# A change to a kernel

A Trainium2 kernel in raw Bass for eight cores. Each change is traced through the code before it is run; then its result is given, and at the end why.

## The inputs

From the reference program:

~~~python
kernel_name = 'mk_prb_d2_jaxref_r8_9e3bfd'
~~~

The reference program's inputs, by name, type and shape, before any split over the cores:

~~~text
L0_attn_x: float32 [2, 1024, 512]
L0_attn_Wq: float32 [512, 16, 32]
L0_attn_bq: float32 [16, 32]
L0_attn_Wk: float32 [512, 16, 8]
L0_attn_bk: float32 [16, 8]
L0_attn_Wv: float32 [512, 16, 8]
L0_attn_bv: float32 [16, 8]
L0_ffn_W: float32 [512, 512]
L0_ffn_b: float32 [512]
L0_ffn_A: float32 [64, 512]
L0_ffn_B: float32 [512, 64]
L0_ffn_gate_w: float32 [4, 512]
L0_ffn_gate_b: float32 [4]
L1_attn_wq: float32 [512, 512]
L1_attn_wk: float32 [512, 512]
L1_attn_wv: float32 [512, 512]
L1_attn_wo: float32 [512, 512]
L1_ffn_A: float32 [4, 16, 512]
L1_ffn_B: float32 [4, 512, 16]
L1_ffn_Wr: float32 [4, 512]
~~~

## The kernel

This version passes the check below. Parts that the changes do not touch are left out, as marked.

~~~python
from contextlib import ExitStack
import concourse.bass as bass
import concourse.mybir as mybir
import numpy as np
F32 = mybir.dt.float32
F32R = mybir.dt.float32r
BF16 = mybir.dt.bfloat16
ALU = mybir.AluOpType
ACT = mybir.ActivationFunctionType
AX = mybir.AxisListType
CORES = 8
P = 128
EMB = 512
CH = EMB // P
BATCH, SEQ = 2, 1024
SHARE = CORES // BATCH
T = SEQ // P
OWN = (0, T // 2)
NQT = len(OWN)
QS = NQT * P
HEADS = 32
HD = EMB // HEADS
HKV = HEADS // 4
REP = HEADS // HKV
NQ = HD * HKV
# ... lines 26 to 29 left out
NEXP, LORA_R = 4, 16
R1 = NEXP * LORA_R
LORA_SCALE = 16.0 / LORA_R ** 0.5
EPS = 1e-5
SM_SCALE = 1.0 / HD ** 0.5
# ... lines 35 to 45 stand in the diff
PIECES = [(h, qt, kh) for qt, kh in ((0, 0), (1, 0), (1, 1)) for h in range(HG)]
SECOND = 2 * HG
def others_before(kb):
    return kb % (T // 2) - (kb % (T // 2) > OWN[0])
def first_query(kb):
    return kb // (T // 2) * P + (0 if kb in OWN else others_before(kb) * P // (SHARE - 1) // 2 * 2)
def masked_to(kb):
    return kb // (T // 2) * P + (P if kb in OWN else min(P, ((others_before(kb) + 1) * P + 1) // (SHARE - 1) + 1))
def after(eng, sem, n):
    if n > 0:
        eng.wait_ge(sem, n)
# ... lines 57 to 64 stand in the diff
    return 16 * 2 * (1 + sum(buffer_of(n) == buffer_of(job) for n in range(job)))
def attention_plan():
    ahead = [("S", u, n) for qt in range(NQT) for u in range(NSTK) for n in range(qt * HG, (qt + 1) * HG)][:EARLY]
    queue = [("S", u, n) for u in range(GROUPS) for n in range(len(PIECES)) if ("S", u, n) not in ahead]
    for u in range(GROUPS):
        at = queue.index(("S", u, len(PIECES) - 1)) + 1
# ... lines 71 to 74 left out
    for x in range(GROUPS * T):
        u, kb = divmod(x, T)
# ... lines 77 to 96 left out
DONE_C = CH - 1
# ... lines 98 to 102 left out
S_RING, X_RING, P_RING = 3, 2, 4
TAIL = S_AT[("TURN", 0)]
def s_bank(k):
    return k % S_RING if k < TAIL else 0
EARLY_AT = (0, 5, EARLY - 5)
SECOND_EARLY = 2
def build(nc, x_d, wq0_d, w0r_d, biases_d, wff_d, lb0_d, wq_d, wk_d, wv_d, wo_d, w1m_d, lb1_d,
          cos_d, sin_d, mask_d, out_d):
    ctx = ExitStack()
    with ctx:
        def sb(name, shape, dt=F32):
# ... lines 114 to 121 stand in the diff
        lb0 = sb("lb0", [R0 + 1, EMB])
        lb1 = sb("lb1", [R1, EMB])
        biases = sb("biases", [P, 3 * NQ + NG0 + EMB])
        bias0, gate_b, raw_bq = biases[:, 0:3 * NQ], biases[:, 3 * NQ:3 * NQ + NG0], biases[:, 3 * NQ + NG0:]
        cos_t = sb("cos_t", [P, T, GF])
# ... lines 127 to 133 stand in the diff
        neg_half = sb("neg_half", [P, 1])
        lowest = sb("lowest", [P, NG0])
# ... lines 136 to 147 left out
        mx0, sm0, rc0 = sb("mx0", [P, HD]), sb("sm0", [P, HD]), sb("rc0", [P, HD])
        rmask = sb("rmask", [P, NG0 - 1])
        midm = sb("midm", [P, R0 + 1])
# ... lines 151 to 165 stand in the diff
            po_s = later.enter_context(nc.sbuf_tensor("po_s", [P, QS], F32))
            on = later.enter_context(nc.sbuf_tensor("on", [P, NQT, HEADS, HD], F32))
# ... lines 168 to 174 stand in the diff
            pass
        wq_p = [sb("wq_hi", [P, CH, EMB], F32R), sb("wq_lo", [P, CH, EMB], F32R)]
        with ExitStack() as early:
            w0_p = [early.enter_context(nc.sbuf_tensor(f"w0_{n}", [P, CH, W0], F32R)) for n in ("hi", "lo")]
            wff_p = [early.enter_context(nc.sbuf_tensor(f"wff_{n}", [P, CH, EMB], F32R)) for n in ("hi", "lo")]
# ... lines 180 to 187 stand in the diff
            on_p = [later.enter_context(nc.sbuf_tensor(f"on_{n}", [P, NQT, CH, P], F32R)) for n in ("hi", "lo")]
            midc_t = later.enter_context(nc.sbuf_tensor("midc_t", [R1, NQT, P], F32))
# ... lines 190 to 202 stand in the diff
        b_tr1, b_p1, b_p2, b_tr2, b_k, b_v, b_kt, b_own = (ps[:, n, :] for n in range(8))
        po = ps[:, 7, 0:QS]
        high_ps = ps[:, 3:7, :].bitcast(F32R)
        lg0, pmax = b_p1[:, 3 * NQ + R0:W0], b_p1[:, W0:W0 + NG0]
        sc_p = b_own[:, 0:HD * HD].rearrange("p (d e) -> p d e", d=HD)
# ... lines 208 to 210 left out
        names = """memz consts bias_in lb0_in wk_in wv_in wq_in wo_in tab_in stair_in
            wq_sum w0_r wff_r wk_r wv_r wq_r wq_ps wq_done wo_r wo_low stair_r
            stat1 agg1 var1 rstd1 nmr1 xn1_r t1_full xn1h_r t1_sub xn1l_r
# ... lines 214 to 222 stand in the diff
        wff_in = [sem(f"wff_in{c}") for c in range(CH)]
        w0_in = [sem(f"w0_in{c}") for c in range(CH)]
        x_in = [sem(f"x_in{t}") for t in range(T)]
        parts_out = [sem(f"parts_out{n}") for n in range(3)]
        first_in = [sem(f"first_in{n}") for n in range(NSTK)]
        tile1_in = [sem(f"tile1_in{n}") for n in range(NSTK)]
        second_in = [sem(f"second_in{n}") for n in range(NSTK)]
        shift_in = [sem(f"shift_in{n}") for n in range(NSTK)]
        x_t = x_d.rearrange("(t p) e -> t p e", p=P)
        rows = "(c p) e -> p c e"
        block = ctx.enter_context(nc.Block())
        @block.sync
        def _(sp):
            sp.dma_start(xs[:, 0, :], x_t[0]).then_inc(x_in[0], 16)
# ... lines 237 to 251 left out
            sp.dma_start(raws[0][:, :, :], wq_d.rearrange(rows, p=P)).then_inc(S["wq_in"], 16)
            sp.dma_start(xs[:, 4, :], x_t[4]).then_inc(x_in[4], 16)
            sp.dma_start(cos_t[:, :, :], cos_d.rearrange("(t p) d -> p t d", p=P)).then_inc(S["tab_in"], 16)
            sp.dma_start(sin_t[:, :, :], sin_d.rearrange("(t p) d -> p t d", p=P)).then_inc(S["tab_in"], 16)
            sp.dma_start(w1m[:, :, :], w1m_d.rearrange(rows, p=P)).then_inc(S["tab_in"], 16)
            sp.dma_start(lb1[:, :], lb1_d).then_inc(S["tab_in"], 16)
            sp.wait_ge(S["wv_r"], 1 + CH)
            sp.dma_start(stair_f[:, :], mask_d).then_inc(S["stair_in"], 16)
            for t in range(5, T):
                sp.dma_start(xs[:, t, :], x_t[t]).then_inc(x_in[t], 16)
            def write_parts(n):
                t, qk = JOBS[n]
                sp.wait_ge(S["low_r"], n + 1)
# ... lines 265 to 285 stand in the diff
                load_keys(u, 0, SEQ, first_in[u % NSTK])
# ... lines 287 to 295 stand in the diff
            for n in range(len(JOBS)):
                write_parts(n)
                if n == JOBS.index((T // 2 - 1, "k")):
                    written(n - 1, n)
                    sp.wait_ge(S["wq_r"], 1)
                    sp.wait_ge(S["wq_done"], CH)
# ... lines 302 to 307 stand in the diff
                    written(JOBS.index((OWN[1], "q")))
                    for u in range(SECOND_EARLY):
                        load_queries(u, P, QS, tile1_in[u])
            written(*range(len(JOBS) - 3, len(JOBS)))
# ... lines 312 to 315 left out
            for e in PLAN:
                if e[0] == "SHIFT":
# ... lines 318 to 321 left out
                    if e[1] == 1:
                        sp.wait_ge(S["v_full"], T)
                        sp.dma_start(wo_raw[:, :, :], wo_d.rearrange(rows, p=P)).then_inc(S["wo_in"], 16)
                elif e[0] == "X" and e[2] == T - 1 and e[1] + NSTK < GROUPS:
                    load_again(e[1] + NSTK)
            for i in range(NQT):
                sp.wait_ge(S["y_r"], i + 1)
                sp.dma_start(out_d[i * P:(i + 1) * P, :], outs[:, i, :]).then_inc(S["y_out"], 16)
            sp.wait_ge(S["y_out"], 16 * NQT)
        @block.gpsimd
        def _(pool):
# ... lines 333 to 338 stand in the diff
            g.memset(midm[:, R0:R0 + 1], 1.0).then_inc(S["consts"], 1)
            pool.wait_ge(S["memz"], 3)
            for m in (ident, identb):
                g.affine_select(out=m[:, :], in_=m[:, :], compare_op=ALU.not_equal, fill=1.0, base=0,
                                pattern=[[-1, P]], channel_multiplier=1).then_inc(S["consts"], 1)
            g.affine_select(out=below[:, :, :], in_=below[:, :, :], compare_op=ALU.is_ge, fill=1.0, base=0,
                            pattern=[[-1, NEXP], [1, NEXP]], channel_multiplier=0).then_inc(S["consts"], 1)
            pool.wait_ge(S["consts"], 6)
            def rstd_of(t, n):
                pool.wait_ge(S[f"var{n}"], t + 1)
                after(pool, S[f"xn{n}_r"], t - 1)
                slot = stat_slot(t, n)
# ... lines 351 to 371 stand in the diff
                h = HD // 2
                pool.wait_ge(S["qkv_r"], t + 1)
                after(pool, S["sc_r"], 2 * t)
                d = half * h
                g.tensor_tensor(prod_qk[:, d:d + h], q[:, d:d + h].unsqueeze(2).broadcast_to([P, h, HD, HKV]),
                                k.unsqueeze(1).broadcast_to([P, h, HD, HKV]), ALU.mult).then_inc(S["prod_r"], 1)
# ... lines 378 to 391 left out
            for t in range(T):
# ... lines 393 to 405 left out
                elif 2 <= t < T - 2:
                    rstd_of(t + 2, 1)
# ... lines 408 to 420 stand in the diff
                    pool.wait_ge(S["x_read"], n + 1)
                    diag = probs[:, n % P_RING, :, OWN.index(kb) * P:(OWN.index(kb) + 1) * P]
                    g.affine_select(out=diag, in_=diag, compare_op=ALU.is_ge, fill=0.0, base=0,
                                    pattern=[[0, HG], [1, P]], channel_multiplier=-1).then_inc(S["sel_r"], 1)
                elif e[1] == 2 and kb % 4 in (1, 2):
# ... lines 426 to 429 left out
        def _(pe):
            te = nc.tensor
            def project(bank, xt, w, done, between={}, stop=True):
                n = bank.shape[-1]
                pairs = [(c, 0, k) for c in range(CH) for k in range(2)] + [(c, 1, 0) for c in range(CH)]
                for i, (c, a, k) in enumerate(pairs):
# ... lines 436 to 439 left out
                    last = te.matmul(bank, xt[a][:, c, :], w[k][:, c, 0:n], start=(i == 0),
                                     stop=(stop and i == len(pairs) - 1))
                last.then_inc(S[done[0]], 1)
            def turn(bank, src, done):
                for c in range(CH):
                    last = te.matmul(bank[:, c * P:(c + 1) * P], src[:, c * P:(c + 1) * P], ident[:, :],
                                     start=(c == 0), stop=(c == CH - 1), is_transpose=True)
                last.then_inc(S[done], 1)
            def take_off(bank, negative, high, done):
                te.matmul(bank.rearrange("p (c n) -> p c n", c=CH), negative[:, :], high, start=False, stop=True,
                          skip_group_check=True).then_inc(S[done], 1)
# ... lines 451 to 464 left out
            def project_k(r, between={}):
                if r == 0:
                    pe.wait_ge(S["wk_r"], 1 + CH)
                pe.wait_ge(S["xn2h_r"], r + 1)
                if r == T - 1:
                    pe.wait_ge(S["x1_r"], T)
                else:
                    after(pe, S["roped_r"], JOBS.index((r - 1, "k")) + 1 if r else 0)
                project(b_own if r == T - 1 else b_k, xn2_pair(r), wk_p, ("k_full", "xn2l_r", r + 1), between)
            def project_v(r, between={}):
                if r == 0:
                    pe.wait_ge(S["wv_r"], 1 + CH)
                    pe.wait_ge(S["wq_done"], CH - 1)
                after(pe, S["v_r"], r)
                project(b_v, xn2_pair(r), wv_p, ("v_full", "xn2l_r", r + 1), between)
            def turn2(r):
                pe.wait_ge(S["xn2_r"], r + 1)
                after(pe, S["xn2l_r"], r)
                if r == 0:
                    pe.wait_ge(S["wv_r"], 1 + CH)
                if r - 1 in OWN:
                    pe.wait_ge(S["roped_r"], JOBS.index((r - 1, "q")) + 1)
                turn(b_tr2, xn2, "t2_full")
            def sub2(r):
                pe.wait_ge(S["xn2h_r"], r + 1)
                take_off(b_tr2, negr, xn2_pair(r)[0][:, :, :], "t2_sub")
            def bank_of(n):
                return b_tr2 if n == len(JOBS) - 1 else b_kt
            def turn_job(n):
                pe.wait_ge(S["roped_r"], n + 1)
                if n == len(JOBS) - 1:
                    pe.wait_ge(S["xn2l_r"], T)
                else:
# ... lines 498 to 506 stand in the diff
                def turn_mid():
                    pe.wait_ge(S["midm_r"], t + 1)
                    te.matmul(b_tr1[0:R0 + 1, 0:P], midm[:, :], ident[:, :], is_transpose=True, start=True,
                              stop=True).then_inc(S["tmid_full"], 1)
                after(pe, S["x1a_r"], t)
                if t == 0:
                    between = {2 * c: lambda c=c: pe.wait_ge(wff_low, c + 1) for c in range(CH)}
                    between[11] = turn_mid
                    pe.wait_ge(S["lb0_in"], 16)
                else:
# ... lines 517 to 524 stand in the diff
                pe.wait_ge(S["midt_r"], t + 1)
                te.matmul(b_p2, mid_t[:, :], lb0[:, :], start=False, stop=True).then_inc(S["p2_full"], 1)
                if t + 1 < T:
                    sub1(t + 1)
# ... lines 529 to 546 stand in the diff
                        pe.wait_ge(S["wq_r"], 1)
                        pe.wait_ge(S["wq_done"], CH)
                        pe.wait_ge(S["tab_in"], 16 * 4)
                    pe.wait_ge(S["xn2l_r"], r + 1)
                    project(b_tr2, xn2_p, wq_p, ("q_full", "xn2l_r", r + 1))
                    after(pe, S["low_r"], jobs[-1] + 1 if jobs else 0)
                    for c in range(CH):
                        for a in range(2):
# ... lines 555 to 561 stand in the diff
            for t in range(T):
                step(t)
            def s_free(e):
                after(pe, S["s_read"], S_AT[e] - S_RING + 1 if S_AT[e] < TAIL else S_AT[e])
                return ps[:, s_bank(S_AT[e]), :]
# ... lines 567 to 584 stand in the diff
            def scores(u, kb):
# ... lines 586 to 605 stand in the diff
                                         start=False, stop=True, skip_group_check=True)
                last.then_inc(S["x_full"], 1)
            def weighted(u, kb):
                n = X_AT[("X", u, kb)]
                if kb in OWN:
                    pe.wait_ge(S["sel_r"], u * NQT + OWN.index(kb) + 1)
                pe.wait_ge(S["x_read"], n + 1)
                if kb == 0:
# ... lines 614 to 620 stand in the diff
                pe.wait_ge(S["po_r"], u + 1)
                bank = s_free(("OUT", u))
                for i in range(NQT):
                    last = te.transpose(bank[:, i * P:(i + 1) * P], po_s[:, i * P:(i + 1) * P], ident[:, :])
                last.then_inc(S["s_full"], 1)
            def turn_done(i):
                if i == 0:
                    pe.wait_ge(S["mid1_r"], NQT)
                bank = s_free(("TURN", i))
# ... lines 630 to 639 left out
            def project_done(i, n):
                bank = ps[:, 1 + i, :]
# ... lines 642 to 647 left out
                if n == 2 * DONE_C + 1:
                    pe.wait_ge(S["s_read"], S_AT[("TURN", i)] + 1)
# ... lines 650 to 652 left out
            def early_pieces(n):
                for _ in range(n):
                    score_piece(*next(early)[1:])
            def piece():
                early_pieces(1)
            q4, k5, k6, k7 = range(len(JOBS) - 4, len(JOBS))
            for name in ("midt_r", "qkv_r", "midm_r", "x1a_r"):
                pe.wait_ge(S[name], T)
# ... lines 661 to 675 stand in the diff
                pe.wait_ge(S[name], len(JOBS))
            pe.wait_ge(S["m_r"], NQT)
            pe.wait_ge(S["ones_r"], 2)
            early_pieces(EARLY - 13)
# ... lines 680 to 699 left out
            for i in range(NQT):
                last = te.matmul(last_c[:, i * P:(i + 1) * P], on[:, i].rearrange("p h d -> p (h d)")[:, DONE_C * P:], ident[:, :],
# ... lines 702 to 704 left out
            te.matmul(last_c.rearrange("p (i n) -> p i n", i=NQT), negr[:, :], on_p[0][:, :, DONE_C, :], start=False, stop=True,
                      skip_group_check=True).then_inc(S["tc_sub"], 1)
            for i in range(NQT):
                for k in range(2):
                    te.matmul(ps[:, 1 + i, :], on_p[0][:, i, DONE_C, :], wo_p[k][:, DONE_C, :], start=False, stop=False,
                              skip_group_check=True)
            pe.wait_ge(S["onl_r"], 1)
            for i in range(NQT):
                te.matmul(ps[:, 1 + i, :], on_p[1][:, i, DONE_C, :], wo_p[0][:, DONE_C, :], start=False, stop=True,
                          skip_group_check=True).then_inc(S["y_full"], 1)
        @block.scalar
        def _(act):
            sc = nc.scalar
# ... lines 718 to 723 left out
            def pair2(t, low):
# ... lines 725 to 732 left out
                sc.copy(flat(pair[low][:, :, :]), b_tr2).then_inc(S["xn2l_r" if low else "xn2h_r"], 1)
            def rank_columns(t):
# ... lines 735 to 737 left out
                for n, hi in enumerate(RANKS):
                    last = sc.activation(midm[:, lo:hi], b_p1[:, 3 * NQ + lo:3 * NQ + hi], ACT.Copy,
                                         scale=1.0 if n == 0 else rmask[:, n - 1:n])
                    lo = hi
                last.then_inc(S["midm_r"], 1)
            def normal(t, n):
                act.wait_ge(S[f"nmr{n}"], t + 1)
                after(act, S[f"t{n}_full"], t)
# ... lines 746 to 758 stand in the diff
                    sc.copy(flat(banks), flat(raw[:, :, :]))
                sc.copy(flat(pair[0][:, :, :]), flat(raw[:, :, :])).then_inc(S[done], 1)
            def high_of_wq(first):
                act.wait_ge(S["wq_in"], 16)
                for c in (first, first + 1):
                    after(act, S["wq_done"], c - 1 if first else 0)
                    sc.copy(high_ps[:, 2 + c % 2, :], raws[0][:, c, :]).then_inc(S["wq_ps"], 1)
            def values(t):
                act.wait_ge(S["v_full"], t + 1)
                sc.copy(vpad[:, t, :, 0:HD], b_v.rearrange("p (h d) -> p h d", d=HD)).then_inc(S["v_r"], 1)
# ... lines 769 to 773 left out
            def step(t):
                r = t - 2
                jobs = [n for n, (k, _) in enumerate(JOBS) if k == t - 3]
# ... lines 777 to 801 left out
                    exponentials0(t)
                if r - 1 in OWN:
# ... lines 804 to 811 stand in the diff
                    high_of(raws[0], wq_p, "wq_r", "wq_in", 16)
                    high_of_wq(2)
# ... lines 814 to 816 left out
                    rank_columns(t + 1)
                elif t + 1 < T:
# ... lines 819 to 825 stand in the diff
                    act.wait_ge(S["m_full"], i + 1)
                    after(act, S["mid1_r"], i)
                    sc.copy(m_s[:, :], b_kt[:, 0:R1 + NEXP]).then_inc(S["m_r"], 1)
            normal(0, 1)
            for c in range(CH):
                act.wait_ge(S["wq_sum"], c + 1)
                sc.copy(w0_p[0][:, c, :], raw0[:, c, :]).then_inc(S["w0_r"], 1)
# ... lines 833 to 843 left out
            for t in range(T):
                step(t)
                if t == 2:
                    act.wait_ge(S["stair_in"], 16)
                    sc.copy(stair[:, :], stair_f[:, :]).then_inc(S["stair_r"], 1)
            q4, k5, k6, k7 = range(len(JOBS) - 4, len(JOBS))
            normal(T - 2, 2)
            pair2(T - 2, 0)
            pair2(T - 2, 1)
# ... lines 853 to 869 stand in the diff
                n = X_AT[("X", u, kb)]
                act.wait_ge(S["x_full"], n + 1)
                after(act, S["pv_done"], n - P_RING + 1)
                q0 = first_query(kb)
                src = ps[:, S_RING + n % X_RING * 2:S_RING + n % X_RING * 2 + 2, :].rearrange("p b (j q) -> p (b j) q", j=2)[:, :, q0:QS]
                sc.activation(probs[:, n % P_RING, :, q0:QS], src, ACT.Exp, scale=SM_SCALE).then_inc(S["x_read"], 1)
            def read_out(u):
                act.wait_ge(S["pv_done"], (u + 1) * T)
                after(act, S["s_full"], S_AT[("OUT", u - 1)] + 1 if u else 0)
                sc.copy(po_s[:, :], po).then_inc(S["po_r"], 1)
            act.wait_ge(S["q_full"], NQT)
# ... lines 881 to 896 left out
        def _(dve):
            v = nc.vector
            def stats(t, n):
                slot = stat_slot(t, n)
# ... lines 901 to 964 left out
            def rope(n):
                t, qk = JOBS[n]
                dve.wait_ge(S[qk + "_full"], (t if qk == "k" else OWN.index(t)) + 1)
                bank = b_tr2 if qk == "q" else b_own if t == T - 1 else b_k
# ... lines 969 to 972 left out
                src = bank.rearrange("p (g d) -> p g d", d=GF)
                s = ropes[:, 1, :].rearrange("p (g d) -> p g d", d=GF)
                for a, b in ((0, h), (h, 0)):
                    last = v.tensor_tensor(s[:, :, a:a + h], src[:, :, b:b + h],
# ... lines 977 to 983 left out
                v.tensor_tensor(roped[n % 2], bank, ropes[:, 1, :], ALU.add).then_inc(S["roped_r"], 1)
# ... lines 985 to 1026 left out
            def step(t):
                b, r = t - 1, t - 3
                todo = list(range(11)) if r in OWN else []
                jobs = [n for n, (k, _) in enumerate(JOBS) if k == r]
# ... lines 1031 to 1110 left out
            def low_of(t, c):
                if t < 3:
                    raw, pair, done = ((raws[0], wk_p, "wk_r"), (raw_v, wv_p, "wv_r"), (raws[0], wq_p, "wq_r"))[t]
                    bank = ps[:, 3 + c, :]
                    if t == 2:
                        dve.wait_ge(S["wq_ps"], c + 1)
                        bank, done = ps[:, 5 + c % 2, :], "wq_done"
                    else:
                        dve.wait_ge(S[done], 1)
                    v.tensor_tensor(pair[1][:, c, :], raw[:, c, :], bank, ALU.subtract).then_inc(S[done], 1)
            def low0(c):
                dve.wait_ge(S["w0_r"], c + 1)
                v.tensor_tensor(w0_p[1][:, c, :], raw0[:, c, :], w0_p[0][:, c, :].bitcast(F32), ALU.subtract).then_inc(w0_low, 1)
# ... lines 1124 to 1130 stand in the diff
                    v.tensor_reduce(raw0[:, c, 0:NQ], raws[0][:, c, :].rearrange("p (f r) -> p f r", r=REP), AX.X,
                                    ALU.add).then_inc(S["wq_sum"], 1)
# ... lines 1133 to 1139 left out
            for c in range(CH):
                dve.wait_ge(S["wff_r"], c + 1)
                v.tensor_tensor(wff_p[1][:, c, :], raws[1][:, c, :], ps[:, 3 + c, :], ALU.subtract).then_inc(wff_low, 1)
            for t in range(T):
                step(t)
            def row_max(u, n):
                h, qt, kh = PIECES[n]
                k = S_AT[("S", u, n)]
                dve.wait_ge(S["s_full"], k + 1)
                if n == 0:
                    after(dve, S["nl_r"], u - NSTK + 1)
                src = ps[:, s_bank(k), :]
                col = pmx[:, u % NSTK, h, qt + kh:qt + kh + 1]
                if qt == kh:
                    after(dve, S["s_read"], k - 1)
                    v.tensor_tensor_reduce(masked[:, k % 2, :], src, stair[:, :], 1.0, -3.0e38, ALU.add, ALU.max, col).then_inc(S["s_read"], 1)
                else:
                    v.tensor_reduce(col, src, AX.X, ALU.max).then_inc(S["s_read"], 1)
            def shift(u):
                dve.wait_ge(S["s_read"], S_AT[("S", u, len(PIECES) - 1)] + 1)
# ... lines 1160 to 1174 stand in the diff
                after(dve, S["s_read"], S_AT[("OUT", u - 1)] + 1 if u else 0)
                src = ps[:, s_bank(k), 0:QS].rearrange("p (i h w) -> p i h w", i=NQT, h=HG)
                v.reciprocal(rsum[:, :, :], src[:, :, :, HD]).then_inc(S["rs_r"], 1)
                dve.wait_ge(S["rs_r"], u + 1)
                for i in range(NQT):
                    last = v.tensor_tensor(on[:, i, u * HG:(u + 1) * HG, :], src[:, i, :, 0:HD],
                                           rsum[:, i, :].unsqueeze(2).broadcast_to([P, HG, HD]), ALU.mult)
                last.then_inc(S["s_read"], 1)
            def split_done(i):
                bank = ps[:, 0, :]
                chunks = bank[:, 0:DONE_C * P].rearrange("p (c n) -> p c n", c=DONE_C)
                dve.wait_ge(S["s_full"], S_AT[("TURN", i)] + 1)
                v.tensor_copy(midc_t[:, i, :], bank[0:R1, DONE_C * P:(DONE_C + 1) * P]).then_inc(S["mct_r"], 1)
                v.tensor_copy(on_p[0][:, i, 0:DONE_C, :], chunks).then_inc(S["onh_r"], 1)
                dve.wait_ge(S["tc_sub"], i + 1)
                v.tensor_copy(on_p[1][:, i, 0:DONE_C, :], chunks).then_inc(S["s_read"], 1)
# ... lines 1191 to 1194 left out
            k5, k6, k7 = range(len(JOBS) - 3, len(JOBS))
# ... lines 1196 to 1228 left out
def token_order(j):
    own = np.arange(j, SEQ, SHARE)
# ... lines 1231 to 1238 left out
def kernel(**inputs):
# ... lines 1240 to 1257 left out
    for c in range(CORES):
# ... lines 1259 to 1261 left out
        own = {"x": a["L0_attn_x"][c // SHARE][order], **shared, "cos": cos, "sin": sin, "stair": stair}
# ... lines 1263 to 1269 left out
    own = [o.reshape(T, P)[list(OWN)].reshape(-1) for o in orders]
# ... lines 1271 to 1274 left out
~~~

## The check

Each version is built for the chip and then run in the instruction-level simulator with its race detector on. The run must end, and the outputs must be finite and agree with the reference within bounds. A version can fail by a data race, a semaphore race, a deadlock, NaN or inf, wrong values, a read of memory that it has not written, or a refusal by the build. The simulator fills memory that was never written with NaN and refuses most reads of bytes that still belong to an earlier tile.

## Change 1, to the kernel above

~~~diff
--- before.py
+++ after.py
@@ -35,11 +35,13 @@
 HG = 4
 GROUPS = HEADS // HG
 GF = HG * HD
-NPARTS = 3
+NPARTS = 2
 NT = NPARTS * (NPARTS + 1) // 2
 KR = NT * HD
+ROWS = P // 2
+PAIRS = HG // 2
+LOADS = 4
 MASKED = -1e30
-ONES = float(np.uint32(0x3F803F80).view(np.float32))
 OW = 32
 NSTK = 4
 HALF = SEQ // 2
@@ -57,8 +59,6 @@
 def stat_slot(t, n):
     return 2 * (n - 1) + t % 2
 JOBS = [(t, qk) for t in range(T) for qk in ("k", "q") if qk == "k" or t in OWN]
-def place(job, k):
-    return k if JOBS[job][1] == "q" else NPARTS - 1 - k
 def buffer_of(job):
     return 2 if job == len(JOBS) - 1 else job % 2
 def parts_written(job):
@@ -114,8 +114,8 @@
             return ctx.enter_context(nc.sbuf_tensor(name, shape, dt))
         def sem(name):
             return ctx.enter_context(nc.semaphore(name))
-        kparts_d = nc.dram_tensor("kparts", [2, CH, NPARTS, GF, SEQ], BF16, kind="Internal").ap()
-        qparts_d = nc.dram_tensor("qparts", [2, CH, NPARTS, GF, QS], BF16, kind="Internal").ap()
+        kparts_d = nc.dram_tensor("kparts", [2, CH, NPARTS, GF, SEQ], F32, kind="Internal").ap()
+        qparts_d = nc.dram_tensor("qparts", [2, CH, NPARTS, GF, QS], F32, kind="Internal").ap()
         xs = sb("xs", [P, T, EMB])
         vpad = sb("vpad", [P, T, HEADS, OW])
         w1m = sb("w1m", [P, CH, R1 + NEXP])
@@ -127,7 +127,6 @@
         sin_t = sb("sin_t", [P, T, GF])
         ident = sb("ident", [P, P])
         identb = sb("identb", [P, P], BF16)
-        negb = sb("negb", [P, P], BF16)
         negr = sb("negr", [P, P], F32R)
         stair = sb("stair", [P, HALF], BF16)
         below = sb("below", [P, NEXP, NEXP])
@@ -151,15 +150,16 @@
         mid_t = sb("mid_t", [R0 + 1, P])
         ropes = sb("ropes", [P, 2, EMB])
         roped = [ropes[:, 0, :], raw_bq]
-        part = [sb(f"part{n}", [P, CH, NPARTS, P], BF16) for n in range(2)]
+        part = [sb(f"part{n}", [P, CH, NPARTS, P], F32R) for n in range(2)]
+        ones_t = sb("ones_t", [2, ROWS])
         m_s = sb("m_s", [P, R1 + NEXP])
         mid1 = sb("mid1", [P, NQT, R1])
         ngm, gsum, grec = sb("ngm", [P, 1]), sb("gsum", [P, 1]), sb("grec", [P, 1])
         eg1 = sb("eg1", [P, NEXP])
         eqm, cnt = (sb(n, [P, NEXP, NEXP]) for n in ("eqm", "cnt"))
         pmx = sb("pmx", [P, NSTK, HG, 3])
-        nshift = sb("nshift", [P, 2, HG, NQT], BF16)
-        shift_t = [sb(f"shift_t{n}", [2 * HG * NQT, P], BF16) for n in range(NSTK)]
+        nshift = sb("nshift", [P, 2, 2, PAIRS, NQT], BF16)
+        shift_t = [sb(f"shift_t{n}", [2 * HG * NQT, P]) for n in range(2)]
         rsum = sb("rsum", [P, NQT, HG])
         with ExitStack() as later:
             masked = later.enter_context(nc.sbuf_tensor("masked", [P, 2, HALF], BF16))
@@ -168,7 +168,7 @@
         prod_qk = sb("prod_qk", [P, HD, HD, HKV])
         with nc.sbuf_tensor("raws1", [P, CH, EMB], F32) as raws1:
             pass
-        with nc.sbuf_tensor("part2", [P, CH, NPARTS, P], BF16) as part2:
+        with nc.sbuf_tensor("part2", [P, CH, NPARTS, P], F32R) as part2:
             part.append(part2)
         prod_av = sb("prod_av", [P, HD, HKV, HD])
         with nc.sbuf_tensor("probs", [P, P_RING, HG, QS], F32) as probs:
@@ -180,8 +180,8 @@
             wk_p = [early.enter_context(nc.sbuf_tensor(f"wk_{n}", [P, CH, EMB], F32R)) for n in ("hi", "lo")]
             wv_p = [early.enter_context(nc.sbuf_tensor(f"wv_{n}", [P, CH, EMB], F32R)) for n in ("hi", "lo")]
         with ExitStack() as later:
-            late_stk = [(later.enter_context(nc.sbuf_tensor(f"q_stk{n}", [P, HG, QS], BF16)),
-                         later.enter_context(nc.sbuf_tensor(f"k_stk{n}", [P, HG, SEQ], BF16))) for n in range(1, NSTK)]
+            late_stk = [(later.enter_context(nc.sbuf_tensor(f"q_stk{n}", [P, PAIRS, QS], F32)),
+                         later.enter_context(nc.sbuf_tensor(f"k_stk{n}", [P, PAIRS, SEQ], F32))) for n in range(1, NSTK)]
             later.enter_context(nc.sbuf_tensor("unused", [P, 2 * CH * (W0 + EMB) - (NSTK - 1) * HG * (QS + SEQ) // 2], F32))
             wo_raw = later.enter_context(nc.sbuf_tensor("wo_raw", [P, CH, EMB], F32))
             wo_p = [later.enter_context(nc.sbuf_tensor(f"wo_{n}", [P, CH, EMB], F32R)) for n in ("hi", "lo")]
@@ -190,13 +190,14 @@
             outs = later.enter_context(nc.sbuf_tensor("outs", [P, NQT, EMB], F32))
         ctx.enter_context(nc.sbuf_tensor("early_weights", [P, 2 * CH * (W0 + 3 * EMB)], F32))
         with ExitStack() as later:
-            q_stk0 = later.enter_context(nc.sbuf_tensor("q_stk0", [P, HG, QS], BF16))
-            k_stk0 = later.enter_context(nc.sbuf_tensor("k_stk0", [P, HG, SEQ], BF16))
+            q_stk0 = later.enter_context(nc.sbuf_tensor("q_stk0", [P, PAIRS, QS], F32))
+            k_stk0 = later.enter_context(nc.sbuf_tensor("k_stk0", [P, PAIRS, SEQ], F32))
         raws = [sb("raws0", [P, CH, EMB]), raws1]
         with nc.sbuf_tensor("raw_v", [P, CH, EMB], F32) as raw_v:
             pass
+        with nc.sbuf_tensor("stair_f", [P, HALF], F32) as stair_f:
+            pass
         raw0 = sb("raw0", [P, CH, W0])
-        stair_f = sb("stair_f", [P, HALF])
         q_stk = [q_stk0] + [q for q, _ in late_stk]
         k_stk = [k_stk0] + [k for _, k in late_stk]
         ps = ctx.enter_context(nc.psum_tensor("ps", [P, 8, 512], F32))
@@ -214,9 +215,9 @@
             p1_full qkv_r lg0_r pmax_r mask_r midm_r tmid_full midt_r ff_done p2_full
             prod_r pav_last sc_r mx_r sub_r pe_r sm_r rc_r pav_r att_r attn_r x1a_r x1_r
             stat2 agg2 var2 rstd2 nmr2 xn2_r t2_full xn2h_r t2_sub xn2l_r
-            k_full v_full q_full v_r turned_r rope_r roped_r kt_full hi_r hi_sub mid_r mid_sub low_r m_full m_r
+            k_full v_full q_full v_r turned_r rope_r roped_r kt_full hi_r hi_sub low_r m_full m_r
             ngm_r lgp_r eg_r gt_r eq_r eqm_r cnt_r rank_r ge_r gsum_r grec_r gate_r mid1_r
-            ones_r pads_r s_full s_read pm_r nh_r nl_r x_full x_read sel_r pv_done po_r rs_r
+            ones_r one_r pads_r s_full s_read pm_r nh_r nl_r x_full x_read sel_r pv_done po_r rs_r
             tc_full onh_r tc_sub onl_r mct_r y_full y_r y_out""".split()
         S = {n: sem(n) for n in names}
         w0_low, wff_low = sem("w0_low"), sem("wff_low")
@@ -265,21 +266,27 @@
                 to, i = (qparts_d, OWN.index(t)) if qk == "q" else (kparts_d, t)
                 for half in range(2):
                     sp.dma_start(to[half, :, :, :, i * P:(i + 1) * P].rearrange("c m r s -> r (c m) s"),
-                                 part[buffer_of(n)][half * GF:(half + 1) * GF].rearrange("r c m s -> r (c m) s")).then_inc(parts_out[buffer_of(n)], 16)
-            def of_group(parts, u):
-                return parts[u % 2, u // 2].rearrange("m (d h) s -> (m d) h s", h=HG)
+                                 part[buffer_of(n)][half * GF:(half + 1) * GF].bitcast(F32).rearrange("r c m s -> r (c m) s")).then_inc(parts_out[buffer_of(n)], 16)
+            def of_group(parts, u, half):
+                return parts[u % 2, u // 2].rearrange("m (d g j) s -> j (m d) g s", g=PAIRS, j=2)[half]
             def load_queries(u, q0, q1, done):
-                at = 0
-                for n in range(NPARTS, 0, -1):
-                    sp.dma_start(q_stk[u % NSTK][at:at + n * HD, :, q0:q1],
-                                 of_group(qparts_d, u)[0:n * HD, :, q0:q1]).then_inc(done, 16)
-                    at += n * HD
+                for half in range(2):
+                    src, at = of_group(qparts_d, u, half)[:, :, q0:q1], half * ROWS
+                    sp.dma_start(q_stk[u % NSTK][at:at + 2 * HD, :, q0:q1], src).then_inc(done, 16)
+                    sp.dma_start(q_stk[u % NSTK][at + 2 * HD:at + KR, :, q0:q1], src[0:HD]).then_inc(done, 16)
             def load_keys(u, k0, k1, done):
-                at = 0
-                for n in range(NPARTS, 0, -1):
-                    sp.dma_start(k_stk[u % NSTK][at:at + n * HD, :, k0:k1],
-                                 of_group(kparts_d, u)[(NPARTS - n) * HD:, :, k0:k1]).then_inc(done, 16)
-                    at += n * HD
+                for half in range(2):
+                    src, at = of_group(kparts_d, u, half)[:, :, k0:k1], half * ROWS
+                    sp.dma_start(k_stk[u % NSTK][at:at + HD, :, k0:k1], src[0:HD]).then_inc(done, 16)
+                    sp.dma_start(k_stk[u % NSTK][at + HD:at + KR, :, k0:k1], src).then_inc(done, 16)
+            def ones_rows(n):
+                if n == 0:
+                    sp.wait_ge(S["one_r"], 1)
+                    sp.wait_ge(S["stair_r"], 1)
+                for half in range(2):
+                    at = half * ROWS + KR
+                    sp.dma_start(k_stk[n][at:at + 2, :, :].rearrange("p g (x s) -> p (g x) s", s=ROWS),
+                                 ones_t[:, :].unsqueeze(1).broadcast_to([2, PAIRS * SEQ // ROWS, ROWS])).then_inc(S["pads_r"], 16)
             def load_again(u):
                 sp.wait_ge(S["x_full"], X_AT[("X", u - NSTK, T - 1)] + 1)
                 load_queries(u, 0, QS, first_in[u % NSTK])
@@ -287,9 +294,11 @@
             def shift_rows(u):
                 slot = u % NSTK
                 sp.wait_ge(S["s_read"], S_AT[("SHIFT", u)] + 1)
-                for n in range(2):
-                    sp.dma_start(q_stk[slot][KR + n:KR + n + 1, :, :].rearrange("p h s -> p (h s)"),
-                                 shift_t[slot][n * HG * NQT:(n + 1) * HG * NQT, :]).then_inc(shift_in[slot], 16)
+                for half in range(2):
+                    for n in range(2):
+                        at, row = half * ROWS + KR + n, (half * 2 + n) * PAIRS * NQT
+                        sp.dma_start(q_stk[slot][at:at + 1, :, :].rearrange("p g s -> p (g s)"),
+                                     shift_t[u % 2][row:row + PAIRS * NQT, :]).then_inc(shift_in[slot], 16)
             def written(*jobs):
                 for n in jobs:
                     sp.wait_ge(parts_out[buffer_of(n)], parts_written(n))
@@ -302,6 +311,7 @@
                     for u in range(NSTK):
                         if u == 1:
                             sp.wait_ge(S["p2_full"], T)
+                        ones_rows(u)
                         load_queries(u, 0, P, first_in[u])
                         load_keys(u, 0, HALF, first_in[u])
                 elif n == JOBS.index((OWN[1], "q")) + 1:
@@ -333,6 +343,7 @@
             g = nc.gpsimd
             g.memset(ident[:, :], 0.0).then_inc(S["memz"], 1)
             g.memset(identb[:, :], 0.0).then_inc(S["memz"], 1)
+            g.memset(ones_t[:, :], 1.0).then_inc(S["one_r"], 1)
             g.memset(below[:, :, :], 0.0).then_inc(S["memz"], 1)
             g.memset(neg_half[:, :], -0.5).then_inc(S["consts"], 1)
             g.memset(lowest[:, :], -3.0e38).then_inc(S["consts"], 1)
@@ -351,21 +362,6 @@
                 g.tensor_tensor(rstd[:, slot], vare[:, slot], neg_half[:, :], ALU.pow).then_inc(S[f"rstd{n}"], 1)
                 pool.wait_ge(S[f"rstd{n}"], t + 1)
                 g.tensor_scalar(nmr[:, slot], agg[:, slot, 0:1], rstd[:, slot], -1.0, ALU.mult, ALU.mult).then_inc(S[f"nmr{n}"], 1)
-            def ones_row(n):
-                if n == 0:
-                    pool.wait_ge(S["wq_r"], 1)
-                    pool.wait_ge(S["wq_done"], CH)
-                    pool.wait_ge(S["stair_r"], 1)
-                else:
-                    pool.wait_ge(S["p2_full"], T)
-                pool.wait_ge(S["prod_r"], 2 * (6 if n == 0 else T))
-                pool.wait_ge(S["pav_r"], 2 * 5 if n == 0 else 2 * T - 1)
-                pool.wait_ge(S["nmr2"], 4 if n == 0 else T)
-                pool.wait_ge(S["nmr1"], T)
-                after(pool, S["pads_r"], n)
-                rows = k_stk[n][KR:KR + 2, :, :].rearrange("p h s -> p (h s)").bitcast(F32)
-                g.memset(rows, ONES).then_inc(S["pads_r"], 1)
-                pool.wait_ge(S["pads_r"], n + 1)
             def products_qk(t, half):
                 q = qkv[:, t % 3, 0:NQ].rearrange("p (d g) -> p d g", g=HKV)
                 k = qkv[:, t % 3, NQ:2 * NQ].rearrange("p (d g) -> p d g", g=HKV)
@@ -408,13 +404,9 @@
                 if t >= 2:
                     products_av(t - 1, 0)
                     products_av(t - 1, 1)
-                if t == 5:
-                    ones_row(0)
             products_av(T - 1, 0)
             rstd_of(T - 2, 2)
             rstd_of(T - 1, 2)
-            for n in range(1, NSTK):
-                ones_row(n)
             for n, e in enumerate(e for e in PLAN if e[0] == "X"):
                 kb = e[2]
                 if kb in OWN:
@@ -498,9 +490,9 @@
                     after(pe, S["low_r"], n)
                 after(pe, S["m_r"], sum(r + 2 < JOBS[n][0] + 3 for r in OWN))
                 turn(bank_of(n), roped[n % 2], "kt_full")
-            def sub_job(n, k):
-                pe.wait_ge(S[("hi_r", "mid_r")[k]], n + 1)
-                take_off(bank_of(n), negb, part[buffer_of(n)][:, :, place(n, k), :], ("hi_sub", "mid_sub")[k])
+            def sub_job(n):
+                pe.wait_ge(S["hi_r"], n + 1)
+                take_off(bank_of(n), negr, part[buffer_of(n)][:, :, 0, :], "hi_sub")
             def step(t):
                 r = t - 2
                 jobs = [n for n, (k, _) in enumerate(JOBS) if k == t - 3]
@@ -517,8 +509,6 @@
                     between = {4: turn_mid}
                 if t == T - 1:
                     between[8] = lambda: turn_job(jobs[0])
-                if t - 4 in OWN:
-                    between[2] = lambda: sub_job(JOBS.index((t - 4, "q")), 1)
                 project(b_p2, xn1_p, wff_p, ("ff_done", "xn1l_r", t + 1), between, stop=False)
                 if t + 1 < T:
                     turn1(t + 1)
@@ -529,18 +519,16 @@
                     between = {7: lambda: turn2(r), 11: lambda: sub2(r)} if r >= 0 else {}
                     if jobs:
                         between[1] = lambda: turn_job(jobs[0])
-                        between[5] = lambda: sub_job(jobs[0], 0)
-                        between[9] = lambda: sub_job(jobs[0], 1)
+                        between[5] = lambda: sub_job(jobs[0])
                     project1(t + 1, between)
                 else:
                     turn2(r)
-                    sub_job(jobs[0], 0)
+                    sub_job(jobs[0])
                     sub2(r)
-                    sub_job(jobs[0], 1)
                 if r >= 0:
                     project_k(r)
                     project_v(r, {8: lambda: turn2(T - 2)} if t == T - 1 else
-                              {6: lambda: turn_job(jobs[1]), 10: lambda: sub_job(jobs[1], 0)} if jobs[1:] else {})
+                              {6: lambda: turn_job(jobs[1]), 10: lambda: sub_job(jobs[1])} if jobs[1:] else {})
                 if r in OWN:
                     i = OWN.index(r)
                     if i == 0:
@@ -555,7 +543,7 @@
                             last = te.matmul(b_kt[:, 0:R1 + NEXP], xn2_p[a][:, c, :].bitcast(F32), w1m[:, c, :],
                                              start=(c == 0 and a == 0), stop=(c == CH - 1 and a == 1))
                     last.then_inc(S["m_full"], 1)
-            pe.wait_ge(S["consts"], 8)
+            pe.wait_ge(S["consts"], 7)
             turn1(0)
             sub1(0)
             project1(0, {2 * c: lambda c=c: pe.wait_ge(w0_low, c + 1) for c in range(CH)})
@@ -567,18 +555,20 @@
             def score_piece(u, n):
                 h, qt, kh = PIECES[n]
                 if n == 0:
-                    pe.wait_ge(first_in[u % NSTK], (u // NSTK + 1) * 16 * 2 * NPARTS)
+                    pe.wait_ge(first_in[u % NSTK], (u // NSTK + 1) * 16 * 2 * LOADS)
                 elif u < NSTK and n == HG:
-                    pe.wait_ge(tile1_in[u], 16 * NPARTS)
+                    pe.wait_ge(tile1_in[u], 16 * LOADS)
                 elif u < NSTK and n == SECOND:
-                    pe.wait_ge(second_in[u], 16 * NPARTS)
+                    pe.wait_ge(second_in[u], 16 * LOADS)
                 bank = s_free(("S", u, n))
-                te.matmul(bank, q_stk[u % NSTK][0:KR, h, qt * P:(qt + 1) * P],
-                          k_stk[u % NSTK][0:KR, h, kh * HALF:(kh + 1) * HALF], start=True, stop=True).then_inc(S["s_full"], 1)
+                g, at = h // 2, h % 2 * ROWS
+                te.matmul(bank, q_stk[u % NSTK][at:at + KR, g, qt * P:(qt + 1) * P].bitcast(F32R),
+                          k_stk[u % NSTK][at:at + KR, g, kh * HALF:(kh + 1) * HALF].bitcast(F32R), start=True, stop=True,
+                          tile_position=(at, 0)).then_inc(S["s_full"], 1)
             def shifts(u):
                 pe.wait_ge(S["nl_r"], u + 1)
                 bank = s_free(("SHIFT", u))
-                te.transpose(bank.bitcast(BF16)[0:2 * HG * NQT, 0:P], nshift[:, :, :, :].rearrange("p n h k -> p (n h k)"),
+                te.transpose(bank.bitcast(BF16)[0:2 * HG * NQT, 0:P], nshift[:, :, :, :, :].rearrange("p j n g k -> p (j n g k)"),
                              identb[:, :]).then_inc(S["s_full"], 1)
             def x_view(n):
                 return ps[:, S_RING + n % X_RING * 2:S_RING + n % X_RING * 2 + 2, :]
@@ -586,20 +576,22 @@
                 n = X_AT[("X", u, kb)]
                 slot = u % NSTK
                 if kb == 0:
-                    pe.wait_ge(shift_in[slot], (u // NSTK + 1) * 32)
+                    pe.wait_ge(shift_in[slot], (u // NSTK + 1) * 64)
                     if u < NSTK:
-                        pe.wait_ge(S["pads_r"], u + 1)
+                        pe.wait_ge(S["pads_r"], 32 * (u + 1))
                 after(pe, S["x_read"], n - X_RING + 1)
                 q0, q1 = first_query(kb), masked_to(kb)
                 view = x_view(n)
                 stairs = kb not in OWN
                 k0 = (kb % (T // 2)) * P
-                for b in range(2):
-                    for j in range(2):
-                        last = te.matmul(view[:, b, j * 256 + q0:(j + 1) * 256], k_stk[slot][0:KR + 2, 2 * b + j, kb * P:(kb + 1) * P],
-                                         q_stk[slot][0:KR + 2, 2 * b + j, q0:QS], start=(j == 0), stop=(j == 1 and not stairs),
-                                         skip_group_check=True)
-                    if stairs:
+                for g in range(PAIRS):
+                    for b in range(2):
+                        rows = slice(b * ROWS, b * ROWS + KR + 2)
+                        last = te.matmul(view[:, b, g * QS + q0:(g + 1) * QS], k_stk[slot][rows, g, kb * P:(kb + 1) * P].bitcast(F32R),
+                                         q_stk[slot][rows, g, q0:QS].bitcast(F32R), start=(g == 0), stop=(g == 1 and not stairs),
+                                         skip_group_check=True, tile_position=(b * ROWS, 0))
+                if stairs:
+                    for b in range(2):
                         at = kb // (T // 2) * P
                         last = te.matmul(view[:, b].rearrange("p (j q) -> p j q", j=2)[:, :, q0:q1], stair[:, k0:k0 + P],
                                          identb[:, q0 - at:q1 - at].unsqueeze(1).broadcast_to([P, 2, q1 - q0]),
@@ -614,7 +606,7 @@
                     after(pe, S["po_r"], u)
                 q0 = first_query(kb)
                 for j in range(HG):
-                    last = te.matmul(po[j * OW:(j + 1) * OW, q0:QS], vpad[:, kb, u * HG + j, :], probs[:, n % P_RING, j, q0:QS],
+                    last = te.matmul(po[j * OW:(j + 1) * OW, q0:QS], vpad[:, kb, u * HG + j, :], probs[:, n % P_RING, j % 2 * PAIRS + j // 2, q0:QS],
                                      start=(kb == 0), stop=(kb == T - 1), tile_position=(0, j * OW))
                 last.then_inc(S["pv_done"], 1)
             def turn_out(u):
@@ -661,15 +653,13 @@
             pe.wait_ge(S["stair_r"], 1)
             early_pieces(2)
             turn_job(q4)
-            project_k(T - 2, {1: lambda: sub2(T - 2), 7: lambda: sub_job(q4, 0), 9: piece, 11: lambda: sub_job(q4, 1)})
-            project_v(T - 2, {3: lambda: turn2(T - 1), 5: lambda: turn_job(k5), 9: lambda: sub_job(k5, 0)})
-            project_k(T - 1, {1: lambda: sub2(T - 1), 3: lambda: sub_job(k5, 1), 5: piece, 6: lambda: turn_job(k6), 8: piece,
-                              9: lambda: sub_job(k6, 0), 11: piece})
+            project_k(T - 2, {1: lambda: sub2(T - 2), 7: lambda: sub_job(q4), 9: piece})
+            project_v(T - 2, {3: lambda: turn2(T - 1), 5: lambda: turn_job(k5), 9: lambda: sub_job(k5)})
+            project_k(T - 1, {1: lambda: sub2(T - 1), 5: piece, 6: lambda: turn_job(k6), 8: piece,
+                              9: lambda: sub_job(k6), 11: piece})
             piece()
-            project_v(T - 1, {1: lambda: sub_job(k6, 1), 4: piece, 8: lambda: turn_job(k7), 9: piece, 11: lambda: sub_job(k7, 0)})
-            early_pieces(2)
-            sub_job(k7, 1)
-            early_pieces(2)
+            project_v(T - 1, {4: piece, 8: lambda: turn_job(k7), 9: piece, 11: lambda: sub_job(k7)})
+            early_pieces(4)
             for name in ("xn2l_r", "v_r"):
                 pe.wait_ge(S[name], T)
             for name in ("roped_r", "low_r"):
@@ -746,13 +736,13 @@
                 sc.activation((xn1 if n == 1 else xn2)[:, :], xs[:, t, :], ACT.Identity, bias=nmr[:, stat_slot(t, n)],
                               scale=rstd[:, stat_slot(t, n)]).then_inc(S[f"xn{n}_r"], 1)
             def job(n, k):
-                act.wait_ge(S[("kt_full", "hi_sub", "mid_sub")[k]], n + 1)
+                act.wait_ge(S[("kt_full", "hi_sub")[k]], n + 1)
                 if k == 0 and buffer_of(n) == 2:
                     act.wait_ge(S["att_r"], 2 * T)
                 elif k == 0 and n >= 2:
                     act.wait_ge(parts_out[buffer_of(n)], parts_written(n - 2))
                 bank = b_tr2 if n == len(JOBS) - 1 else b_kt
-                sc.copy(part[buffer_of(n)][:, :, place(n, k), :], bank.rearrange("p (c n) -> p c n", c=CH)).then_inc(S[("hi_r", "mid_r", "low_r")[k]], 1)
+                sc.copy(part[buffer_of(n)][:, :, k, :], bank.rearrange("p (c n) -> p c n", c=CH)).then_inc(S[("hi_r", "low_r")[k]], 1)
             def high_of(raw, pair, done, wait, n, banks=None):
                 act.wait_ge(S[wait], n)
                 if banks is not None:
@@ -804,8 +794,6 @@
                     i = OWN.index(r - 1)
                     act.wait_ge(S["ngm_r"], i + 1)
                     sc.activation(eg1[:, :], m_s[:, R1:], ACT.Exp, bias=ngm[:, :]).then_inc(S["eg_r"], 1)
-                if jobs:
-                    job(jobs[0], 2)
                 if r >= 0:
                     pair2(r, 1)
                 if t == 2:
@@ -819,7 +807,7 @@
                     exponentials0(t)
                     rank_columns(t + 1)
                 for n in jobs[1:] if t < T - 1 else ():
-                    for k in range(3):
+                    for k in range(NPARTS):
                         job(n, k)
                 if r in OWN:
                     i = OWN.index(r)
@@ -853,17 +841,15 @@
             job(q4, 0)
             values(T - 3)
             job(q4, 1)
-            job(q4, 2)
             normal(T - 1, 2)
             job(k5, 0)
             pair2(T - 1, 0)
             job(k5, 1)
             pair2(T - 1, 1)
-            job(k5, 2)
             values(T - 2)
-            for k in range(3):
+            for k in range(NPARTS):
                 job(k6, k)
-            for k in range(3):
+            for k in range(NPARTS):
                 job(k7, k)
             values(T - 1)
             def exponentials(u, kb):
@@ -1124,7 +1110,6 @@
             stats(0, 1)
             dve.wait_ge(S["consts"], 6)
             v.tensor_scalar(negr[:, :], ident[:, :], -1.0, None, ALU.mult).then_inc(S["consts"], 1)
-            v.tensor_scalar(negb[:, :], ident[:, :], -1.0, None, ALU.mult).then_inc(S["consts"], 1)
             for c in range(CH + 1):
                 if c < CH:
                     dve.wait_ge(w0_in[c], 32)
@@ -1160,15 +1145,17 @@
                 v.tensor_tensor(pmx[:, u % NSTK, :, 1:2], pmx[:, u % NSTK, :, 1:2], pmx[:, u % NSTK, :, 2:3], ALU.max).then_inc(S["pm_r"], 1)
                 dve.wait_ge(S["pm_r"], u + 1)
                 after(dve, S["s_full"], S_AT[("SHIFT", u - 1)] + 1 if u else 0)
-                v.tensor_scalar(nshift[:, 0], pmx[:, u % NSTK, :, 0:NQT], -1.0, None, ALU.mult).then_inc(S["nh_r"], 1)
+                own = pmx[:, u % NSTK, :, 0:NQT].rearrange("p (g j) k -> p j g k", j=2)
+                v.tensor_scalar(nshift[:, :, 0], own, -1.0, None, ALU.mult).then_inc(S["nh_r"], 1)
                 dve.wait_ge(S["nh_r"], u + 1)
-                v.scalar_tensor_tensor(out=nshift[:, 1], in0=pmx[:, u % NSTK, :, 0:NQT], scalar=-1.0, in1=nshift[:, 0],
+                v.scalar_tensor_tensor(out=nshift[:, :, 1], in0=own, scalar=-1.0, in1=nshift[:, :, 0],
                                        op0=ALU.mult, op1=ALU.subtract).then_inc(S["nl_r"], 1)
             def shift_copy(u):
                 k = S_AT[("SHIFT", u)]
                 dve.wait_ge(S["s_full"], k + 1)
-                after(dve, shift_in[u % NSTK], u // NSTK * 32)
-                v.tensor_copy(shift_t[u % NSTK][:, :], ps[:, s_bank(k), :].bitcast(BF16)[0:2 * HG * NQT, 0:P]).then_inc(S["s_read"], 1)
+                if u >= 2:
+                    dve.wait_ge(shift_in[(u - 2) % NSTK], ((u - 2) // NSTK + 1) * 64)
+                v.tensor_copy(shift_t[u % 2][:, :].bitcast(F32R), ps[:, s_bank(k), :].bitcast(BF16)[0:2 * HG * NQT, 0:P]).then_inc(S["s_read"], 1)
             def divide(u):
                 k = S_AT[("OUT", u)]
                 dve.wait_ge(S["s_full"], k + 1)
~~~

### Trace

**Step 1. Hunks in order.**
- Constants: `NPARTS` 3→2, so `NT`=3 and `KR`=48. New `ROWS`=64, `PAIRS`=2, `LOADS`=4. `ONES` and `place` go.
- DRAM parts, `part` and the stacks become 4-byte. `negb` goes; `ones_t`, a new `nshift` layout and two `shift_t` buffers come.
- `stair_f` now lies over the space of `raw0`/`raw_v`.
- Semaphores: `mid_r` and `mid_sub` go, `one_r` comes, and `pads_r` is now raised by DMAs.
- SP: new `of_group`, loads, `ones_rows` and `shift_rows`. Pool: `ones_row` goes.
- PE: one `sub_job` per job, row-tiled `score_piece` and `scores`, a new `probs` index. ACT: two copies per job. DVE: `consts` loses one increment, and `shift_copy` has a new guard.

**Step 2. Do the stacked products pair correctly?** Queries: `at:at+32` gets (hi, lo) and `at+32:at+48` gets hi. Keys: `at:at+16` gets hi and `at+16:at+48` gets (hi, lo). The rows pair as hi·hi, lo·hi, hi·lo. In `(d g j)` head h = 2g+j, and `score_piece` reads `g, at = h // 2, h % 2 * ROWS`. The stride of m is 64 rows, equal to 16 steps of d at 4 rows, so `(m d)` merges. The values line up.

**Step 3. Load counts.** `load_queries` issues 4 DMAs and `load_keys` 4. For u=0 `first_in[0]` reaches 8·16=128, and the wait is 1·16·2·4=128. `tile1_in` gives 64 against `16 * LOADS`=64. At u=4 `load_again` adds 128, against a wait of 256. Each of these waits takes the whole total issued so far on its semaphore, so no later DMA can stand in.

**Step 4. Row tiles and banks.** The Trainium skill's page on PSUM says two row tiles may not write one bank at once. In `scores`, b=0 uses rows 0:50 and `view[:, 0]`; b=1 uses rows 64:114 and `view[:, 1]`: separate banks. g=0 has start and clears its bank; g=1 writes disjoint columns, whose bits are then clear, so it overwrites. Stairs follow with a full-height operand whose row groups overlap both tiles, in program order. `score_piece` for h=0, 1, 2 lands in successive `s_bank` values 0, 1, 2, and the fourth waits for `s_read`. The banks stay apart.

**Step 5. Head order after the exponential.** `src` flattens (b j), so the slot is b·2+g. `weighted` reads `j % 2 * PAIRS + j // 2`: heads 0, 1, 2, 3 take slots 0, 2, 1, 3. Head 1 is b=1, g=0, slot 2. Agreement.

**Step 6. Shift rows.** The transpose orders columns (j n g k), 16 in all. `row = (half*2+n)*4` takes four rows (g k), and the destination row has g·256+k·128. The four DMAs give 64, and PE waits 64 for u=0 and 128 for u=4. `shift_t[0]` is rewritten at u=2 after `shift_in[0]`≥64, and at u=6 after `shift_in[0]`≥128. The write-after-read is guarded.

**Step 7. Removed waits and overlays.** `stair_f` is filled after `wv_r` ≥ 1+CH, which follows the last low subtraction from `raw_v`. `k_stk0` spans bytes 2048 to 10240 from the start of `raws0`, touching `stair_f`; `ones_rows(0)` waits for `stair_r`, and the SP has waited for `wq_r` and `wq_done`. For n≥1 the SP waits for `p2_full`=T. `memz` still counts three, because `ones_t` has its own `one_r`, which SP awaits. `consts` reaches 6+1=7, and PE waits 7. Part buffers grow 2·1024 B and the move of `stair_f` gives back up to 2048 B; the total cannot be formed, since the line of `W0` is left out.

**Step 8. Job chain.** ACT copies hi, raising `hi_r`; PE takes it off with `negr`, raising `hi_sub`; ACT copies low, raising `low_r`. The next `turn_job(n)` waits for `low_r` n, except the last, which waits for `xn2l_r`. The last `sub_job(k7)` precedes the wait `low_r`=len(JOBS). Nothing still names the removed `mid_*`. Some ACT lines placing `job(jobs[0], ...)` are left out.

**Step 9. Are `pads_r` waits tied to their own DMAs?** Writers: `ones_rows(n)` issues two DMAs, each `.then_inc(S["pads_r"], 16)`. It runs in `for u in range(NSTK)`, giving increments 32 for u=0 and 32 each for u=1, 2, 3, all on one semaphore. Between them SP waits only for `p2_full` ahead of u=1 and for `one_r`/`stair_r` at n=0; it never waits for `pads_r`. The reader is `pe.wait_ge(S["pads_r"], 32 * (u + 1))` in `scores(u, 0)`: 32 for u=0, 64 for u=1, 96 for u=2, 128 for u=3.

Can 32 be met without both u=0 DMAs landed? The rows for n=1..3 are issued with no completion wait on those of n=0. The Trainium skill's page on DMA says completion is not FIFO per issuing engine, and that two DMAs in flight sharing one semaphore let the later one's engine completions fill the earlier one's count. So 16 from n=0's first half and 16 from an n=1 DMA make 32.

**Step 10. Does another edge close it?** PE first waits for `shift_in[0]`≥64. That chain goes through `s_read`, DVE and SP's later `shift_rows`, and shows that the ones DMAs were issued. `first_in[0]` counts the loads, which are different DMAs. No printed line waits for n=0's ones before n=1's are issued. The removed Pool code had `pool.wait_ge(S["pads_r"], n + 1)` after every memset; nothing replaces it. Only u=3's wait of 128 equals the full total. The suspicion stands, for u=0, 1 and 2.

**Step 11. Weighing.** The arithmetic, banks, layouts and other counts close. The fault is the shared `pads_r`: partial thresholds that increments of different in-flight DMAs can meet. The code structure makes this ambiguous on every schedule, even if the data arrive in time. The semaphore finding should be reported first. The forecast is a semaphore race at the `pads_r` wait of `scores(0, 0)`.

Verdict before the run: it fails with a semaphore race (chance of passing: 14 in 100).

### Result

The version was refused by the build.

~~~text
AssertionError: scalar_tensor_tensor: in0 lowers to [[48, 128], [3, 2], [6, 2], [1, 2]], which has 3 free dimensions of more than one element; the compiler back end takes at most two besides the partition dimension (contiguous dimensions merge: slice or rearrange the operand so that they do, or issue one scalar_tensor_tensor per outer index) (the compiler back end: "ScalarTensorTensor instruction requires 2D or 3D inputs")
  line 1255, in kernel: build(nc, *args)
  line 882, in build: @block.vector
  line 1206, in _: shift(u)
  line 1151, in shift: v.scalar_tensor_tensor(out=nshift[:, :, 1], in0=own, scalar=-1.0, in1=nshift[:, :, 0],
~~~

## Trying a fix

The message refuses `in0` of `scalar_tensor_tensor` in `shift`: [48, 128] is the partition dimension, and [3, 2], [6, 2], [1, 2] are three free ones where two are allowed. Change 1 set `own` to `p j g k` over `pmx`, whose heads lie 3 apart: with h = 2g+j, j steps 3, g steps 6 and k steps 1, and nothing merges. Before it the operand was heads by tiles, two dimensions. The layout is wanted, so the repair issues one instruction per j; each `own[:, j]` has only g and k. The second one raises `nl_r`. The `tensor_scalar` above it was accepted and stays. The unfixed finding of step 9 is mended too: `ones_rows` waits for `32 * n` on `pads_r`, so later increments follow those already counted.

~~~diff
--- before.py
+++ after.py
@@ -281,4 +281,5 @@
                     sp.dma_start(k_stk[u % NSTK][at + HD:at + KR, :, k0:k1], src).then_inc(done, 16)
             def ones_rows(n):
+                after(sp, S["pads_r"], 32 * n)
                 if n == 0:
                     sp.wait_ge(S["one_r"], 1)
@@ -1149,6 +1150,8 @@
                 v.tensor_scalar(nshift[:, :, 0], own, -1.0, None, ALU.mult).then_inc(S["nh_r"], 1)
                 dve.wait_ge(S["nh_r"], u + 1)
-                v.scalar_tensor_tensor(out=nshift[:, :, 1], in0=own, scalar=-1.0, in1=nshift[:, :, 0],
-                                       op0=ALU.mult, op1=ALU.subtract).then_inc(S["nl_r"], 1)
+                for j in range(2):
+                    last = v.scalar_tensor_tensor(out=nshift[:, j, 1], in0=own[:, j], scalar=-1.0, in1=nshift[:, j, 0],
+                                                  op0=ALU.mult, op1=ALU.subtract)
+                last.then_inc(S["nl_r"], 1)
             def shift_copy(u):
                 k = S_AT[("SHIFT", u)]
~~~

Each half has two free dimensions, the halves write disjoint columns, and `nl_r` still rises once per group, after both in the DVE's order. The waits on `pads_r` take 32, 64 and 96, exactly what was issued before each, and these DMAs depend on nothing later, so no deadlock arises. The risk left is that the build stopped before anything ran: values, row-tiled products and the overlays are first tested now. A pass is somewhat more likely than not. Chance of passing: 66 in 100.

The patched version passed the check.

The run confirms that with one instruction per j the build accepts `shift`, and the rest of the check passes; the patched version was not run on a chip. The patch cures the refusal and keeps the new layout at the price of a second DVE instruction per group. The wait in `ones_rows` was not tested alone, so the run does not prove its need; it gives up overlap between the ones DMAs of successive slots. Storing `pmx` with j outside g would mend the operand too.

## Why change 1 failed

The deciding rule is the build's: besides the partition dimension, `scalar_tensor_tensor` takes at most two free dimensions of more than one element, after contiguous ones merge. Only `own` broke it. The outer j has the smaller step, so j and g cannot merge, and k covers less than one step of g. `nshift[:, :, 0]` and `nshift[:, :, 1]` were never the trouble: their g and k merge. Before the change, the slice kept the heads in stored order, as one dimension.

On a chip. The build refuses this version, so no program exists and nothing reaches a chip.

The trace in hindsight. Step 6 went wrong by omission. It checked the order "columns (j n g k), 16 in all" but never the instruction that fills them, and no step lowered `own` to steps and counts. Step 1 recorded only a "new `nshift` layout". Step 11's "banks, layouts and other counts close" was therefore too wide.

Step 11's forecast, a semaphore race, was not the result. It rested on the suspicion of steps 9 and 10: partial waits on the shared `pads_r`. Their arithmetic holds, since 16 from each of two slots' DMAs also makes 32. The build stopped first, so this was never run without the added wait. The patched version passed with that wait, which orders each slot's increments after those already counted; whether the detector would have reported the lines without it is not shown. Step 11's "ambiguous on every schedule" holds for the count, which for u=0, 1 and 2 does not tell whose increments it has. A build refusal also ranks ahead of any race in the simulator.

To carry over. For every operand of a `scalar_tensor_tensor`, above all one whose dimensions a rearrange splits and swaps, write out the steps and counts, merge what is contiguous, and check that at most two free dimensions remain.
